# FFN tail rework: rounding on GpSimd, fp32 transposes of the rounded hidden rows, down projection in another PSUM bank, and one swap in the ps_a schedule

A Trainium2 kernel in raw Bass, reviewed for correctness before it was run.

## The reference

~~~python
import numpy as np
import jax
import jax.numpy as jnp
def _softmax(x, axis=-1):
    return jax.nn.softmax(x, axis=axis)
def _gelu(x):
    return jax.nn.gelu(x, approximate=True)
def _silu(x):
    return jax.nn.silu(x)
def _sigmoid(x):
    return jax.nn.sigmoid(x)
def _layernorm(x, axis=-1, eps=1e-05):
    m = jnp.mean(x, axis=axis, keepdims=True)
    v = jnp.var(x, axis=axis, keepdims=True)
    return (x - m) / jnp.sqrt(v + eps)
def _scatter_add(tgt, idx, src, axis=0):
    return tgt.at[idx].add(src)
def _segment_sum(src, seg, n):
    return jax.ops.segment_sum(src, seg, n)
kernel_name = 'mk_xattn_ffn_d1_seqx_r8_3dfa0d'
def setup_inputs(seed: int=0):
    np.random.seed(seed)
    _w = jnp.asarray
    def _rec_inputs():
        import jax
        import jax.numpy as jnp
        _rk = jax.random.key(seed)
        x = 7.22e-05 + 1 * jax.random.normal(jax.random.fold_in(_rk, 1), (8, 128, 256), jnp.float32)
        _lenS = 128 - jax.random.randint(jax.random.fold_in(_rk, 7), (8,), 0, max(1, 128 // 4) + 1, jnp.int32)
        _lenS2 = 128 - jax.random.randint(jax.random.fold_in(_rk, 8), (8,), 0, max(1, 128 // 4) + 1, jnp.int32)
        _ctx_2048P = jax.random.normal(jax.random.fold_in(_rk, 11), (8, 16, 256), jnp.float32)
        _ctx_2048c = jax.random.dirichlet(jax.random.fold_in(_rk, 511), 0.3 * jnp.ones((16,), jnp.float32), (8, 128))
        _ctx_2048t = jnp.einsum('bsk,bkd->bsd', _ctx_2048c, _ctx_2048P)
        _ctx_2048t = _ctx_2048t * jax.lax.rsqrt(jnp.mean(jnp.square(_ctx_2048t)) + 1e-12) * 0.953939
        ctx_2048 = 4.13588e-05 + 0.999923 * (_ctx_2048t + 0.3 * jax.random.normal(jax.random.fold_in(_rk, 611), (8, 128, 256), jnp.float32))
        _validS = jnp.arange(128)[None, :] < _lenS[:, None]
        _validS2 = jnp.arange(128)[None, :] < _lenS2[:, None]
        _causal = jnp.tril(jnp.ones((128, 128), dtype=bool))
        mask_SxS2_bc0 = jnp.logical_not(jnp.broadcast_to(_validS2[0:1, :], (128, 128)))
        mask_BxS2_bk0 = jnp.logical_not(jnp.broadcast_to(_validS2[:, :], (8, 128)))
        return (x, ctx_2048, mask_SxS2_bc0, mask_BxS2_bk0)
    x, ctx_2048, mask_SxS2_bc0, mask_BxS2_bk0 = _rec_inputs()
    def _L0_xattn_setup():
        import jax, jax.numpy as jnp
        import numpy as np
        B, LQ, LKV = (4, 128, 128)
        HID, H, G = (256, 32, 8)
        HD = HID // H
        HPG = H // G
        key = jax.random.key(seed)
        ks = jax.random.split(key, 10)
        s = 0.02
        inp = {'X': jax.random.normal(ks[0], (B, LQ, HID), jnp.float32), 'encoder_output': jax.random.normal(ks[1], (B, LKV, HID), jnp.float32), 'causal_mask': jnp.triu(jnp.ones((LQ, LKV), bool), 1), 'padding_mask': jnp.zeros((B, LKV), bool).at[B // 2:, LKV - LKV // 4:].set(True), 'Wq': jax.random.normal(ks[2], (HID, HID), jnp.float32) * s, 'bq': jnp.zeros((HID,), jnp.float32), 'Wk': jax.random.normal(ks[3], (G * HD, HID), jnp.float32) * s, 'bk': jnp.zeros((G * HD,), jnp.float32), 'Wv': jax.random.normal(ks[4], (G * HD, HID), jnp.float32) * s, 'bv': jnp.zeros((G * HD,), jnp.float32), 'Wo': jax.random.normal(ks[5], (HID, HID), jnp.float32) * s, 'bo': jnp.zeros((HID,), jnp.float32)}
        return inp
    _L0_xattn_all = _L0_xattn_setup()
    _L0_xattn_in = {k: v for k, v in _L0_xattn_all.items() if k in ('Wq', 'bq', 'Wk', 'bk', 'Wv', 'bv', 'Wo', 'bo')}
    del _L0_xattn_all
    def _L0_ffn_setup():
        import jax, jax.numpy as jnp
        import numpy as np
        EPS = 1e-05
        RMS_EPS = 1e-06
        def activation_quant(x, num_bits=8):
            qn = -2 ** (num_bits - 1)
            qp = 2 ** (num_bits - 1) - 1
            xf = x.astype(jnp.float32)
            s = qp / jnp.clip(jnp.max(jnp.abs(xf), axis=-1, keepdims=True), EPS, None)
            return (jnp.clip(jnp.round(xf * s), qn, qp) / s).astype(x.dtype)
        def weight_quant(w):
            wf = w.astype(jnp.float32)
            s = 1.0 / jnp.clip(jnp.mean(jnp.abs(wf)), EPS, None)
            return (jnp.clip(jnp.round(wf * s), -1.0, 1.0) / s).astype(w.dtype)
        def bit_linear(x, w):
            qx = x + jax.lax.stop_gradient(activation_quant(x) - x)
            qw = w + jax.lax.stop_gradient(weight_quant(w) - w)
            return jnp.einsum('bsh,oh->bso', qx, qw)
        def rms_norm(x, weight, eps=RMS_EPS):
            xf = x.astype(jnp.float32)
            var = jnp.mean(xf * xf, axis=-1, keepdims=True)
            return weight * (xf * jax.lax.rsqrt(var + eps)).astype(x.dtype)
        key = jax.random.key(seed)
        k1, k2, k3, k4 = jax.random.split(key, 4)
        B, S, H, I = (2, 256, 256, 1024)
        scale = 1.0 / np.sqrt(H)
        return {'x': jax.random.normal(k1, (B, S, H), dtype=jnp.float32), 'w_gate': jax.random.normal(k2, (I, H), dtype=jnp.float32) * scale, 'w_up': jax.random.normal(k3, (I, H), dtype=jnp.float32) * scale, 'w_down': jax.random.normal(k4, (H, I), dtype=jnp.float32) * (1.0 / np.sqrt(I)), 'ln_weight': jnp.ones((I,), dtype=jnp.float32)}
    _L0_ffn_all = _L0_ffn_setup()
    _L0_ffn_in = {k: v for k, v in _L0_ffn_all.items() if k in ('w_gate', 'w_up', 'w_down', 'ln_weight')}
    del _L0_ffn_all
    return {'x': x, 'ctx_2048': ctx_2048, 'mask_SxS2_bc0': mask_SxS2_bc0, 'mask_BxS2_bk0': mask_BxS2_bk0, 'L0_xattn_Wq': _L0_xattn_in['Wq'], 'L0_xattn_bq': _L0_xattn_in['bq'], 'L0_xattn_Wk': _L0_xattn_in['Wk'], 'L0_xattn_bk': _L0_xattn_in['bk'], 'L0_xattn_Wv': _L0_xattn_in['Wv'], 'L0_xattn_bv': _L0_xattn_in['bv'], 'L0_xattn_Wo': _L0_xattn_in['Wo'], 'L0_xattn_bo': _L0_xattn_in['bo'], 'L0_ffn_w_gate': _L0_ffn_in['w_gate'], 'L0_ffn_w_up': _L0_ffn_in['w_up'], 'L0_ffn_w_down': _L0_ffn_in['w_down'], 'L0_ffn_ln_weight': _L0_ffn_in['ln_weight']}
def reference(x, ctx_2048, mask_SxS2_bc0, mask_BxS2_bk0, L0_xattn_Wq, L0_xattn_bq, L0_xattn_Wk, L0_xattn_bk, L0_xattn_Wv, L0_xattn_bv, L0_xattn_Wo, L0_xattn_bo, L0_ffn_w_gate, L0_ffn_w_up, L0_ffn_w_down, L0_ffn_ln_weight):
    import jax
    import jax.numpy as jnp
    def _L0_xattn_ref(X, encoder_output, causal_mask, padding_mask, Wq, bq, Wk, bk, Wv, bv, Wo, bo):
        import jax, jax.numpy as jnp
        import numpy as np
        B, LQ, LKV = (4, 128, 128)
        HID, H, G = (256, 32, 8)
        HD = HID // H
        HPG = H // G
        b = X.shape[0]
        q = X @ Wq.T + bq
        k = encoder_output @ Wk.T + bk
        v = encoder_output @ Wv.T + bv
        q = q.reshape(b, LQ, G, HPG, HD).transpose(0, 2, 3, 1, 4)
        k = k.reshape(b, LKV, G, HD).transpose(0, 2, 1, 3)
        v = v.reshape(b, LKV, G, HD).transpose(0, 2, 1, 3)
        scores = jnp.einsum('bgrqd,bgkd->bgrqk', q, k) / jnp.sqrt(jnp.float32(HD))
        scores = jnp.where(causal_mask[None, None, None, :, :], -jnp.inf, scores)
        scores = jnp.where(padding_mask[:, None, None, None, :], -jnp.inf, scores)
        w = jax.nn.softmax(scores, axis=-1)
        out = jnp.einsum('bgrqk,bgkd->bgrqd', w, v)
        out = out.reshape(b, H, LQ, HD).transpose(0, 2, 1, 3).reshape(b, LQ, HID)
        return out @ Wo.T + bo
    def _L0_ffn_ref(x, w_gate, w_up, w_down, ln_weight):
        import jax, jax.numpy as jnp
        import numpy as np
        EPS = 1e-05
        RMS_EPS = 1e-06
        def activation_quant(x, num_bits=8):
            qn = -2 ** (num_bits - 1)
            qp = 2 ** (num_bits - 1) - 1
            xf = x.astype(jnp.float32)
            s = qp / jnp.clip(jnp.max(jnp.abs(xf), axis=-1, keepdims=True), EPS, None)
            return (jnp.clip(jnp.round(xf * s), qn, qp) / s).astype(x.dtype)
        def weight_quant(w):
            wf = w.astype(jnp.float32)
            s = 1.0 / jnp.clip(jnp.mean(jnp.abs(wf)), EPS, None)
            return (jnp.clip(jnp.round(wf * s), -1.0, 1.0) / s).astype(w.dtype)
        def bit_linear(x, w):
            qx = x + jax.lax.stop_gradient(activation_quant(x) - x)
            qw = w + jax.lax.stop_gradient(weight_quant(w) - w)
            return jnp.einsum('bsh,oh->bso', qx, qw)
        def rms_norm(x, weight, eps=RMS_EPS):
            xf = x.astype(jnp.float32)
            var = jnp.mean(xf * xf, axis=-1, keepdims=True)
            return weight * (xf * jax.lax.rsqrt(var + eps)).astype(x.dtype)
        h = jax.nn.silu(bit_linear(x, w_gate)) * bit_linear(x, w_up)
        h = rms_norm(h, ln_weight)
        return bit_linear(h, w_down)
    x = x + _L0_xattn_ref(_layernorm(x, axis=-1), ctx_2048, mask_SxS2_bc0, mask_BxS2_bk0, L0_xattn_Wq, L0_xattn_bq, L0_xattn_Wk, L0_xattn_bk, L0_xattn_Wv, L0_xattn_bv, L0_xattn_Wo, L0_xattn_bo)
    x = x + _L0_ffn_ref(_layernorm(x, axis=-1), L0_ffn_w_gate, L0_ffn_w_up, L0_ffn_w_down, L0_ffn_ln_weight)
    return x
_drawn_inputs = setup_inputs
def setup_inputs(seed=0):
    import zlib
    import numpy as np
    out = dict(_drawn_inputs(seed))
    spreads = {'L0_xattn_bq': (0.0, 0.757),
     'L0_xattn_bk': (0.0, 0.8),
     'L0_xattn_bv': (0.0, 0.1),
     'L0_xattn_bo': (0.0, 0.1),
     'L0_ffn_ln_weight': (1.0, 0.2)}
    factors = {'L0_xattn_Wq': 5.245, 'L0_xattn_Wk': 5.151}
    for name, (base, spread) in spreads.items():
        noise = np.random.default_rng([zlib.crc32(name.encode()), seed]).standard_normal(out[name].shape)
        drawn = base * np.exp(spread * noise) if base else spread * noise
        out[name] = jnp.asarray(drawn.astype(out[name].dtype))
    for name, factor in factors.items():
        out[name] = (out[name] * factor).astype(out[name].dtype)
    return out
~~~

## The kernel before

This version passed the check below.

Parts that the change does not touch are left out, as marked.

~~~python
from contextlib import ExitStack
import concourse.bass as bass
from concourse import mybir
ALU = mybir.AluOpType
ACT = mybir.ActivationFunctionType
F32 = mybir.dt.float32
BF16 = mybir.dt.bfloat16
F16 = mybir.dt.float16
U8 = mybir.dt.uint8
AX_X = mybir.AxisListType.X
P = 128
HD = 8
NJ = 4
NHH = 2
NR = 4
Q = 32
BIG = -float(2 ** 100)
MROW = 24
MSCALE = 256.0
ROUND = 12582912.0
LN_EPS, RMS_EPS, QEPS = 1e-5, 1e-6, 1e-5
QP = 127.0
OFF = 3
NBUF = 3
def xattn_ffn(nc, x, ctx_in, causal, padding, wq, bq, wk, bk, wv, bv, wo, bo, wg, wu, wd, lnw, out):
    B, S, H = x.shape
    I = wg.shape[0]
    KB = H // P
    IB = I // P
    HALF = 512
    NC = I // HALF
    NG = NHH * NJ
    PL = NHH * NR
    SC = float(HD) ** -0.5
    assert S == P and NG * NR * HD == H and PL == 8
    with ExitStack() as ctx:
        def sb(name, shape, dt):
            return ctx.enter_context(nc.sbuf_tensor(name, shape, dt))
        def sem(name):
            return ctx.enter_context(nc.semaphore(name))
        ps_max = ctx.enter_context(nc.psum_tensor("ps_max", [P, 2, HALF], F32))
        ps_exp = ctx.enter_context(nc.psum_tensor("ps_exp", [P, 2, HALF], F32))
        ps_pv = ctx.enter_context(nc.psum_tensor("ps_pv", [P, 2, HALF], F32))
        ps_a = ctx.enter_context(nc.psum_tensor("ps_a", [P, HALF], F32))
        ps_b = ctx.enter_context(nc.psum_tensor("ps_b", [P, HALF], F32))
        X = sb("X", [P, B, H], F32)
        C = sb("C", [P, B, H], F32)
# ... lines 48 to 84 left out
        QA = sb("QA", [P, NBUF, PL, P], F16)
        KZ = sb("KZ", [P, NBUF, NHH, NJ, P], F16)
        V = sb("V", [P, B, NG, Q], F32)
# ... lines 88 to 90 left out
        PT = sb("PT", [P, 8, HALF], F32)
        OT = sb("OT", [P, NHH, HALF], F32)
        rden = sb("rden", [P, 2, NR, NJ], F32)
        at = sb("at", [P, 2, H], F32)
        atT = sb("atT", [P, KB, P], F32)
        X1 = sb("X1", [P, B, H], F32)
        bn2 = sb("bn2", [P, B, 6], F32)
        mv2 = sb("mv2", [P, B, 2], F32)
# ... lines 99 to 101 left out
        amx = sb("amx", [P, B], F32)
        sx = sb("sx", [P, B], F32)
        rsx = sb("rsx", [P, B], F32)
        xy = sb("xy", [P, 2, H], F32)
        xq = sb("xq", [P, B, H], BF16)
        wsum = sb("wsum", [P, 3], F32)
        wmean = sb("wmean", [P, 3], F32)
        wscale = sb("wscale", [P, 3], F32)
        junk = sb("junk", [P, IB * H], BF16)
        wg_q = sb("wg_q", [P, IB, H], BF16)
        wu_q = sb("wu_q", [P, IB, H], BF16)
        wd_q = sb("wd_q", [P, KB, I], BF16)
        wgT = sb("wgT", [P, KB, I], BF16)
        wuT = sb("wuT", [P, KB, I], BF16)
        wdT = sb("wdT", [P, IB, H], BF16)
        sg_gate = sb("sg_gate", [P, B], F32)
        su_up = sb("su_up", [P, B], F32)
        su_sq = sb("su_sq", [P, B], F32)
        xqT = sb("xqT", [P, 2, KB, P], BF16)
        sil = sb("sil", [P, 2, HALF], F32)
        hh_, hw, hy = (raw[:, :].rearrange("p (n i) -> p n i", n=2) for raw in (wg_raw, wu_raw, wd_raw))
        hq = sb("hq", [P, 2, I], BF16)
        hqT = sb("hqT", [P, 2, IB, P], BF16)
        ssq = sb("ssq", [P, B], F32)
        hmx = sb("hmx", [P, B], F32)
        sm = sb("sm", [P, B, 8], F32)
        Y = sb("Y", [P, B, H], F32)
        in_x0, in_x, in_c0, in_c = sem("in_x0"), sem("in_x"), sem("in_c0"), sem("in_c")
        in_x1, in_c1, in_wq, in_wkv, in_wo, in_bias, in_mask, in_bo = (sem(n) for n in ("in_x1", "in_c1", "in_wq", "in_wkv", "in_wo", "in_bias", "in_mask", "in_bo"))
        in_ffn = [sem(f"in_ffn{n}") for n in range(3)]
        in_lnw = sem("in_lnw")
        consts = sem("consts")
        bufs = sem("bufs")
        vz, v_ones = sem("vz"), sem("v_ones")
        kz_clear = sem("kz_clear")
        pool_step = sem("pool_step")
        dve_step = sem("dve_step")
        act_step = sem("act_step")
        cmask = sem("cmask")
        w_tr = sem("w_tr")
        w_ev = sem("w_ev")
        mask_ready = sem("mask_ready")
        stats1 = sem("stats1")
# ... lines 145 to 151 left out
        a_full, a_free = sem("a_full"), sem("a_free")
        b_full, b_free = sem("b_full"), sem("b_free")
        k_split, q_split = sem("k_split"), sem("q_split")
        max_full, max_read = sem("max_full"), sem("max_read")
        m_half = sem("m_half")
        m_land = [sem("m_land0"), sem("m_land1")]
        exp_full, exp_done = sem("exp_full"), sem("exp_done")
        pv_full, pv_read = sem("pv_full"), sem("pv_read")
        stats2 = sem("stats2")
        xq_ready = sem("xq_ready")
        abs_done = sem("abs_done")
        wsc_ready = sem("wsc_ready")
        w_quant = sem("w_quant")
        t_full = sem("t_full")
        t_act, t_dve = sem("t_act"), sem("t_dve")
        x_full, x_free = sem("x_full"), sem("x_free")
        g_full, sil_done, u_read = sem("g_full"), sem("sil_done"), sem("u_read")
        h_done = sem("h_done")
        ssq_done = sem("ssq_done")
        sh_ready = sem("sh_ready")
        pw_in, pw_out = sem("pw_in"), sem("pw_out")
        hy_done = sem("hy_done")
        hq_done = sem("hq_done")
        ht_full, ht_free = sem("ht_full"), sem("ht_free")
        o_full, o_free = sem("o_full"), sem("o_free")
        out_done = sem("out_done")
        SLOTS = range(-2, B + 4)
        b_use = {}
        for t in SLOTS:
            for kind, b in (("m", t - 1), ("at", t - 3), ("n0", t - 2), ("o", t - 3), ("n1", t - 2)):
                if 0 <= b < B:
                    b_use[kind, b] = len(b_use)
        A_AT = {(-2, 1): ("xc", 0), (-2, 3): ("proj", 0), (-1, 1): ("kt", 0), (-1, 3): ("qt", 0),
                (0, 0): ("xc", 1), (0, 2): ("proj", 1), (0, 4): ("kt", 1),
                (0, 5): ("xc", 2), (0, 6): ("proj", 2), (0, 7): ("qt", 1)}
        for t in range(1, B):
            A_AT.update({(t, i): (kind, f) for i, kind, f in
                         ((1, "xc", t + 2), (3, "proj", t + 2), (4, "kt", t + 1), (6, "qt", t + 1)) if f < B})
        a_uses = {use: n for n, (_, use) in enumerate(sorted(A_AT.items()))}
        def a_use(kind, f):
            return a_uses[kind, f]
        WP = 1024
        NWP = 3 * IB * H // WP
        def wpart(n, quantised=False):
            k, c = divmod(n, NWP // 3)
            cols = slice(WP * c, WP * c + WP)
            if quantised:
                return (wg_q, wu_q, wd_q)[k][:, :, :].rearrange("p a b -> p (a b)")[:, cols]
            return (wg_raw, wu_raw, wd_raw)[k][:, cols]
        def w_slot(n):
            return WSLOT + (NWP - 1) * n // NWP
        WSLOT = 2
        STEPS = [(t, i) for t in SLOTS for i in range(8)]
        LAST_EXP = (B + 1, OFF + 1)
        HEAD = [s for s in STEPS if s <= LAST_EXP]
        CUTS = [(B + 1, 7), (B + 2, 4), (B + 2, 7), STEPS[-1]]
        PERIODS = range(B + 4)
        def tail(n):
            if n >= len(CUTS):
                return []
            return [s for s in STEPS if (CUTS[n - 1] if n else LAST_EXP) < s <= CUTS[n]]
        ABS_STEP = {(0, 2): 0, (0, 4): 1, (0, 7): 2}
        TR_STEP = {(B - 1, 1): 0, (B - 1, 2): 1, (B - 1, 4): 2, (B - 1, 5): 3, (B, 1): 4, (B, 2): 5}
        a_h = ps_a[:, :].bitcast(F16)
        b_h = ps_b[:, :].bitcast(F16)
        block = ctx.enter_context(nc.Block())
        @block.sync
        def _(sp):
# ... lines 220 to 235 left out
            for b in range(B):
                sp.wait_ge(b_free, b_use["m", b] + 1)
                sp.dma_start(QA[MROW:P:Q, b % NBUF, :, :],
                             mT[:, b % 2, :]).then_inc(m_land[b % 2], 16)
            for n in range(B):
                sp.wait_ge(o_free, n + 1)
                sp.dma_start(out[n, :, :], Y[:, n, :]).then_inc(out_done, 16)
            sp.wait_ge(out_done, 16 * B)
        @block.gpsimd
        def _(pool):
            g = nc.gpsimd
            steps = [0]
            def after(ins):
                steps[0] += 1
                ins.then_inc(pool_step, 1)
                pool.wait_ge(pool_step, steps[0])
            g.memset(id_f[:, :], 0.0).then_inc(pool_step, 1)
            g.memset(id_h[:, :], 0.0).then_inc(pool_step, 1)
            g.memset(id_b[:, :], 0.0).then_inc(pool_step, 1)
            steps[0] = 3
            pool.wait_ge(pool_step, 3)
            for m in (id_f, id_h, id_b):
                g.affine_select(out=m[:, :], in_=m[:, :], compare_op=ALU.not_equal, fill=1.0, base=0,
                                pattern=[[-1, P]], channel_multiplier=1).then_inc(consts, 1)
            g.memset(ones_f[:, :], 1.0).then_inc(consts, 1)
            g.memset(neg_half[:, :], -0.5).then_inc(consts, 1)
            def norm1_scale(b):
                pool.wait_ge(stats1, b + 1)
                if b == 0:
                    pool.wait_ge(consts, 5)
                after(g.tensor_scalar(var1[:, b:b + 1], mv1[:, b, 1:2], LN_EPS, None, ALU.add))
                g.tensor_tensor(rs1[:, b:b + 1], var1[:, b:b + 1], neg_half[:, 0:1], ALU.pow).then_inc(rs1_ready, 1)
            def residual_bias(f):
                if f == 0:
                    pool.wait_ge(in_bo, 16)
                g.tensor_tensor(xb[:, f, :], X[:, f, :], bo_bc[:, :], ALU.add).then_inc(xb_ready, 1)
            def split_k(f):
                pool.wait_ge(a_free, a_use("proj", f) + 1)
                if f >= 2:
                    pool.wait_ge(a_full, a_use("kt", f - 2) + 1)
                dst = k_st[:, f % 2, :, :, :].rearrange("p a j s -> p (a j) s")
                src = kf[:, f % 2, :].rearrange("p (n d) -> p n d", d=HD)
# ... lines 278 to 280 left out
            def split_q(f, h):
                if f >= 2:
                    pool.wait_ge(a_full, a_use("qt", f - 2) + 1)
                dst = q_st[:, f % 2, NR * h:NR * h + NR, :, :]
                src = qf[:, f % 2, P * h:P * h + P].rearrange("p (j r d) -> p r j d", j=NJ, r=NR)
# ... lines 286 to 288 left out
            def half_max(b):
                pool.wait_ge(max_read, 8 * b + 8)
                if b >= 2:
                    pool.wait_ge(b_full, b_use["m", b - 2] + 1)
                g.tensor_scalar(mh[:, b % 2, :], mx[:, b % 2, :, :].rearrange("p j n -> p (j n)"),
                                1.0 / MSCALE, None, ALU.mult).then_inc(m_half, 1)
            def norm2_scale(b):
                pool.wait_ge(stats2, b + 1)
                after(g.tensor_scalar(var2[:, b:b + 1], mv2[:, b, 1:2], LN_EPS, None, ALU.add))
                g.tensor_tensor(rs2[:, b:b + 1], var2[:, b:b + 1], neg_half[:, 0:1], ALU.pow).then_inc(rs2_ready, 1)
            def round_w(n):
                if n == 0:
                    pool.wait_ge(wsc_ready, 1)
                k = n // (NWP // 3)
                g.tensor_scalar(wpart(n), wpart(n), wscale[:, k:k + 1], ROUND, ALU.mult, ALU.add).then_inc(w_round, 1)
            def ternary_w(n):
                pool.wait_ge(w_clip, n + 1)
                g.tensor_scalar(wpart(n, True), wpart(n), 1.0, -ROUND, ALU.mult, ALU.add).then_inc(w_quant, 1)
            def step(t, i):
                f = t + 1
# ... lines 309 to 333 left out
            g.memset(k_st[:, :, :, :, :].rearrange("p a b c d -> p (a b c d)").bitcast(F32), 0.0).then_inc(bufs, 1)
            pool.wait_ge(bufs, 2)
            for n in range(2):
                g.memset(k_st[:, n, :, :, MROW:MROW + 1], -MSCALE).then_inc(bufs, 1)
            pool.wait_ge(bufs, 4)
            g.memset(V[:, :, :, :].rearrange("p a b c -> p (a b c)"), 0.0).then_inc(vz, 1)
            pool.wait_ge(vz, 1)
            g.memset(V[:, :, :, HD:HD + 1], 1.0).then_inc(v_ones, 1)
            norm1_scale(1)
            g.dma_start(bo_bc[:, :], bo.partition_broadcast(P)).then_inc(in_bo, 16)
            for t, i in HEAD:
                step(t, i)
            def weigh(n):
                pool.wait_ge(u_read, NC * n + NC)
                if n == 0:
                    pool.wait_ge(in_lnw, 16)
                if n >= 2:
                    pool.wait_ge(hy_done, n - 1)
                g.tensor_tensor(hw[:, n % 2, :], hh_[:, n % 2, :], lnw_bc[:, :], ALU.mult).then_inc(hw_done, 1)
            def power(n):
                pool.wait_ge(pw_in, n + 1)
                g.tensor_tensor(sm[:, n, 1:2], sm[:, n, 0:1], neg_half[:, 0:1], ALU.pow).then_inc(pw_out, 1)
            def integers_h(n):
                pool.wait_ge(hy_done, n + 1)
                if n >= 2:
                    pool.wait_ge(ht_full, n - 1)
                g.tensor_scalar(hq[:, n % 2, :], hy[:, n % 2, :], 1.0, -ROUND, ALU.mult, ALU.add).then_inc(hq_done, 1)
            for n in PERIODS:
                for t, i in tail(n):
                    step(t, i)
                if 0 <= n - 1 < B:
                    power(n - 1)
                if 0 <= n - 2 < B:
                    integers_h(n - 2)
                if n < B:
                    weigh(n)
        @block.scalar
        def _(act):
            a = nc.scalar
            act.dma_start(wq_raw[:, :, :], wq.rearrange("(o p) h -> p o h", p=P)).then_inc(in_wq, 16)
            act.dma_start(wkv_raw[0:P // 2, :], wk).then_inc(in_wkv, 16)
            act.dma_start(wkv_raw[P // 2:P, :], wv).then_inc(in_wkv, 16)
            act.wait_ge(w_tr, 1)
            a.activation(wqT[:, :, :].rearrange("p a b -> p (a b)"), ps_max[:, 0, :], ACT.Copy).then_inc(w_ev, 1)
            def evac_wkv():
                act.wait_ge(w_tr, 2)
                a.activation(wkvT[:, :, :].rearrange("p a b -> p (a b)"), ps_max[:, 1, 0:KB * P], ACT.Copy).then_inc(w_ev, 1)
            def evac_xc(f):
                act.wait_ge(a_full, a_use("xc", f) + 1)
                a.activation(xcT[:, :, :].rearrange("p a b -> p (a b)"), ps_a[:, :], ACT.Copy).then_inc(a_free, 1)
            def evac_q(f):
                act.wait_ge(a_full, a_use("qt", f) + 1)
                if f >= NBUF:
                    act.wait_ge(exp_full, 8 * (f - NBUF) + 8)
                a.activation(QA[:, f % NBUF, :, :].rearrange("p a b -> p (a b)"), a_h, ACT.Copy).then_inc(a_free, 1)
            def exp_bank(e):
                act.wait_ge(exp_full, e + 1)
                if e >= 8:
                    act.wait_ge(pv_full, (e - 8) // 4 + 1)
                a.activation(PT[:, e % 8, :], ps_exp[:, e % 2, :], ACT.Exp, scale=SC).then_inc(exp_done, 1)
            def evac_o(u):
                act.wait_ge(pv_full, u + 1)
                if u >= 2:
                    act.wait_ge(b_full, b_use[("n0", "n1")[u % 2], u // 2 - 1] + 1)
                a.activation(OT[:, u % 2, :], ps_pv[:, u % 2, :], ACT.Copy).then_inc(pv_read, 1)
            def evac_at(b):
                act.wait_ge(b_full, b_use["at", b] + 1)
                a.activation(atT[:, :, :].rearrange("p a b -> p (a b)"), ps_b[:, 0:KB * P], ACT.Copy).then_inc(b_free, 1)
            def evac_m(b):
                act.wait_ge(b_full, b_use["m", b] + 1)
                if b == WSLOT - 1:
                    act.wait_ge(wsc_ready, 1)
                if b >= 2:
                    act.wait_ge(m_land[b % 2], 16 * (b // 2))
                a.activation(mT[:, b % 2, :], b_h[0:NJ * PL, 0:P], ACT.Copy).then_inc(b_free, 1)
            def abs_sum(k):
                act.wait_ge(in_ffn[k], 16)
                if k:
                    act.wait_ge(abs_done, k)
                a.activation(junk[:, :], (wg_raw, wu_raw, wd_raw)[k][:, :], ACT.Abs,
                             accum_out=wsum[:, k:k + 1]).then_inc(abs_done, 1)
            def evac_wT(n):
                act.wait_ge(t_full, 2 * n + 1)
                dst = (wgT[:, 0, :], wuT[:, 0, :], wdT[:, 0:IB // 2, :].rearrange("p a b -> p (a b)"))[n]
                a.activation(dst, ps_a[:, :].bitcast(BF16), ACT.Copy).then_inc(t_act, 1)
            def step(t, i):
                kind, f = A_AT.get((t, i), (None, None))
                if kind == "xc":
                    evac_xc(f)
                    if f == 0:
# ... lines 424 to 430 left out
                if (e - 2) % 4 == 3 and 0 <= u < 2 * B:
                    evac_o(u)
                if kind == "qt":
                    evac_q(f)
                if i == 2 and 0 <= t - 3 < B:
                    evac_at(t - 3)
                if TR_STEP.get((t, i), 1) % 2 == 0:
                    evac_wT(TR_STEP[t, i] // 2)
                if t == -1 and i == 5:
                    act.wait_ge(w_tr, 3)
                    a.activation(woT[:, :, :].rearrange("p a b -> p (a b)"), ps_exp[:, 0, :], ACT.Copy).then_inc(w_ev, 1)
                if (t, i) in ABS_STEP:
                    abs_sum(ABS_STEP[t, i])
            for t, i in HEAD:
                step(t, i)
            def silu(n, c):
                k = NC * n + c
                act.wait_ge(g_full, k + 1)
                if k >= 2:
                    act.wait_ge(u_read, k - 1)
                a.activation(sil[:, k % 2, :], ps_max[:, k % 2, :], ACT.Silu, scale=sg_gate[:, n:n + 1]).then_inc(sil_done, 1)
            def square(n):
                act.wait_ge(u_read, NC * n + NC)
                act.wait_ge(abs_done, 3 + n)
                a.activation(junk[:, 0:I], hh_[:, n % 2, :], ACT.Square, accum_out=ssq[:, n:n + 1]).then_inc(abs_done, 1)
            def round_h(n):
                act.wait_ge(sh_ready, n + 1)
                if n >= 2:
                    act.wait_ge(hq_done, n - 1)
                a.activation(hy[:, n % 2, :], hw[:, n % 2, :], ACT.Copy, scale=sm[:, n, 4:5], bias=ROUND).then_inc(hy_done, 1)
            def evac_h(n):
                act.wait_ge(ht_full, n + 1)
                a.activation(hqT[:, n % 2, :, :].rearrange("p a b -> p (a b)"), ps_pv[:, 0, :].bitcast(BF16),
                             ACT.Copy).then_inc(ht_free, 1)
            for n in PERIODS:
                for t, i in tail(n):
                    step(t, i)
                if n < B:
                    silu(n, 0)
                    silu(n, 1)
                if 0 <= n - 2 < B:
                    round_h(n - 2)
                if n < B:
                    square(n)
                if 0 <= n - 3 < B:
                    evac_h(n - 3)
        @block.vector
        def _(dve):
            v = nc.vector
            steps = [0]
            def after(ins):
                steps[0] += 1
                ins.then_inc(dve_step, 1)
                dve.wait_ge(dve_step, steps[0])
            def stats_x(b):
                after(v.bn_stats(bn1[:, b, :], X[:, b, :]))
                v.bn_aggr(mv1[:, b, :], bn1[:, b, :]).then_inc(stats1, 1)
            def norm1(f):
                dve.wait_ge(rs1_ready, f + 1)
                if f >= 2:
                    dve.wait_ge(a_full, a_use("xc", f - 2) + 1)
                v.tensor_scalar(xn[:, f % 2, :], X[:, f, :], mv1[:, f, 0:1], rs1[:, f:f + 1],
                                ALU.subtract, ALU.mult).then_inc(xn_ready, 1)
            dve.wait_ge(in_x0, 16)
            stats_x(0)
# ... lines 496 to 505 left out
            def query_mask():
                dve.wait_ge(in_mask, 48)
                after(v.tensor_scalar(causal_b[:, :], causal_u8[:, :], BIG, None, ALU.mult))
                v.tensor_scalar(pad_b[:, :], pad_u8[:, :], BIG, None, ALU.mult).then_inc(cmask, 1)
                v.scalar_tensor_tensor(mask_q[:, :, :], padrow_u8[:, :, :], BIG,
                                       causal_b[:, :].unsqueeze(1).to_broadcast([P, B, P]), ALU.mult, ALU.add).then_inc(mask_ready, 1)
            def first_split_q():
                dve.wait_ge(bufs, 4)
                dst = q_st[:, 0, NR:2 * NR, :, :]
                src = qf[:, 0, P:2 * P].rearrange("p (j r d) -> p r j d", j=NJ, r=NR)
                dve.wait_ge(a_free, a_use("proj", 0) + 1)
                after(v.tensor_copy(dst[:, :, :, 0:HD], src))
                v.tensor_copy(dst[:, :, :, HD:2 * HD], dst[:, :, :, 0:HD])
                v.tensor_tensor(dst[:, :, :, 2 * HD:3 * HD], src, dst[:, :, :, 0:HD], ALU.subtract).then_inc(q_split, 1)
            def key_mask():
                dve.wait_ge(w_tr, 4)
                after(v.tensor_copy(mask_t[:, :], ps_exp[:, 1, :].bitcast(BF16)[:, 0:P + B]))
                v.tensor_tensor(mask_k[:, :, :], mask_t[:, 0:P].unsqueeze(1).to_broadcast([P, B, P]),
                                mask_t[:, P:P + B].unsqueeze(2).to_broadcast([P, B, P]), ALU.add).then_inc(mask_ready, 1)
            def max_bank(n):
                b, pl = n // 8, n % 8
# ... lines 527 to 530 left out
            def weight_scales():
                dve.wait_ge(b_full, b_use["m", WSLOT - 1] + 1)
                after(v.tensor_scalar(wmean[:, :], ps_b[:, 256:259], 1.0 / (I * H), QEPS, ALU.mult, ALU.max))
                v.reciprocal(wscale[:, :], wmean[:, :]).then_inc(wsc_ready, 1)
            def normalise(b, h):
                dve.wait_ge(b_full, b_use[("n0", "n1")[h], b] + 1)
                src = ps_b[:, :].rearrange("p (r j c) -> p r j c", r=NR, j=NJ)
                after(v.reciprocal(rden[:, h, :, :], src[:, :, :, HD]))
                v.tensor_tensor(at[:, b % 2, P * h:P * h + P].rearrange("p (j r d) -> p r j d", j=NJ, r=NR),
                                src[:, :, :, 0:HD],
                                rden[:, h, :, :].unsqueeze(3).to_broadcast([P, NR, NJ, HD]), ALU.mult).then_inc(b_free, 1)
            def evac_proj(f):
                dve.wait_ge(a_full, a_use("proj", f) + 1)
                if f >= 2:
                    dve.wait_ge(q_split, 2 * (f - 1))
                    dve.wait_ge(k_split, f - 1)
                v.tensor_tensor(kf[:, f % 2, :], ps_a[:, H:H + P // 2], bkv_bc[:, 0:P // 2], ALU.add)
                v.tensor_tensor(V[:, f, :, 0:HD], ps_a[:, H + P // 2:H + P].rearrange("p (n d) -> p n d", d=HD),
                                bkv_bc[:, P // 2:P].rearrange("p (n d) -> p n d", d=HD), ALU.add)
                v.tensor_tensor(qf[:, f % 2, :], ps_a[:, 0:H], bq_bc[:, :], ALU.add).then_inc(a_free, 1)
            def evac_k(f):
                dve.wait_ge(a_full, a_use("kt", f) + 1)
# ... lines 553 to 559 left out
            def residual(b):
                dve.wait_ge(b_full, b_use["o", b] + 1)
                dve.wait_ge(xb_ready, b + 1)
                v.tensor_tensor(X1[:, b, :], ps_b[:, 0:H], xb[:, b, :], ALU.add).then_inc(b_free, 1)
                dve.wait_ge(b_free, b_use["o", b] + 1)
                after(v.bn_stats(bn2[:, b, :], X1[:, b, :]))
                v.bn_aggr(mv2[:, b, :], bn2[:, b, :]).then_inc(stats2, 1)
            def quant_x(b):
# ... lines 568 to 573 left out
                after(v.tensor_scalar(xy[:, b % 2, :], y, rsx[:, b:b + 1], ROUND, ALU.mult, ALU.add))
                v.tensor_scalar(xq[:, b, :], xy[:, b % 2, :], ROUND, None, ALU.subtract).then_inc(xq_ready, 1)
            def clip_w(n):
                dve.wait_ge(w_round, n + 1)
                v.tensor_scalar(wpart(n), wpart(n), ROUND - 1.0, ROUND + 1.0, ALU.max, ALU.min).then_inc(w_clip, 1)
            def evac_wT(n):
                dve.wait_ge(t_full, 2 * n + 2)
# ... lines 581 to 623 left out
            def scales(b0, b1):
                after(v.tensor_scalar(sg_gate[:, b0:b1], sx[:, b0:b1], wmean[:, 0:1], None, ALU.mult))
                after(v.tensor_scalar(su_up[:, b0:b1], sx[:, b0:b1], wmean[:, 1:2], None, ALU.mult))
                after(v.scalar_tensor_tensor(su_sq[:, b0:b1], su_up[:, b0:b1], 1.0 / I, su_up[:, b0:b1], ALU.mult, ALU.mult))
            def evac_xq(n):
                dve.wait_ge(x_full, n + 1)
                v.tensor_copy(xqT[:, n % 2, :, :].rearrange("p a b -> p (a b)"),
                              ps_a[:, :].bitcast(BF16)[:, 0:KB * P]).then_inc(x_free, 1)
            def gate_up(n, c):
                k = NC * n + c
                dve.wait_ge(sil_done, k + 1)
                if c == 0 and n >= 2:
                    dve.wait_ge(abs_done, 3 + n - 1)
                    dve.wait_ge(hw_done, n - 1)
                v.tensor_tensor(hh_[:, n % 2, HALF * c:HALF * c + HALF], ps_exp[:, k % 2, :], sil[:, k % 2, :],
                                ALU.mult).then_inc(u_read, 1)
            def h_max(n):
                dve.wait_ge(hw_done, n + 1)
                v.tensor_reduce(hmx[:, n:n + 1], hw[:, n % 2, :], AX_X, ALU.max, apply_absolute_value=True).then_inc(h_done, 1)
            def mean_square(n):
                dve.wait_ge(abs_done, 3 + n + 1)
                v.tensor_scalar(sm[:, n, 0:1], ssq[:, n:n + 1], su_sq[:, n:n + 1], RMS_EPS, ALU.mult, ALU.add).then_inc(pw_in, 1)
            def scale_h(n):
                s = lambda k: sm[:, n, k:k + 1]
                dve.wait_ge(pw_out, n + 1)
                v.tensor_scalar(s(2), su_up[:, n:n + 1], s(1), None, ALU.mult).then_inc(h_done, 1)
                dve.wait_ge(h_done, 2 * n + 2)
                after(v.tensor_scalar(s(5), hmx[:, n:n + 1], s(2), QEPS, ALU.mult, ALU.max))
                after(v.reciprocal(s(3), s(5)))
                v.tensor_scalar(s(4), s(3), s(2), QP, ALU.mult, ALU.mult).then_inc(sh_ready, 1)
                after(v.tensor_scalar(s(6), s(5), wmean[:, 2:3], 1.0 / QP, ALU.mult, ALU.mult))
            def result(n):
                dve.wait_ge(o_full, n + 1)
                v.scalar_tensor_tensor(Y[:, n, :], ps_pv[:, 1, 0:H], sm[:, n, 6:7], X1[:, n, :], ALU.mult, ALU.add).then_inc(o_free, 1)
            scales(0, B - 2)
            for n in PERIODS:
                for t, i in tail(n):
                    step(t, i)
                if n == len(CUTS):
                    scales(B - 2, B)
                if n == 0:
                    evac_xq(0)
                if n + 1 < B:
                    evac_xq(n + 1)
                if n < B:
                    gate_up(n, 0)
                    gate_up(n, 1)
                if 0 <= n - 1 < B:
                    mean_square(n - 1)
                    h_max(n - 1)
                    scale_h(n - 1)
                if 0 <= n - 4:
                    result(n - 4)
        @block.tensor
        def _(pe):
            T = nc.tensor
            mm = nc.tensor.matmul
            pe.wait_ge(consts, 5)
            pe.wait_ge(in_wq, 16)
            for o in range(KB):
                for k in range(KB):
                    last = T.transpose(ps_max[:, 0, H * k + P * o:H * k + P * o + P], wq_raw[:, o, P * k:P * k + P], id_f[:, :])
            last.then_inc(w_tr, 1)
            def wkv_T():
                pe.wait_ge(in_wkv, 32)
                for k in range(KB):
                    last = T.transpose(ps_max[:, 1, P * k:P * k + P], wkv_raw[:, P * k:P * k + P], id_f[:, :])
                last.then_inc(w_tr, 1)
            def xc_T(f):
                if f:
                    pe.wait_ge(a_free, a_use("xc", f))
                pe.wait_ge(xn_ready, f + 1)
                if f <= 2:
# ... lines 697 to 702 left out
            def project(f):
                pe.wait_ge(a_free, a_use("proj", f))
                if f == 0:
                    pe.wait_ge(w_ev, 2)
# ... lines 707 to 717 left out
            def q_T(f):
                pe.wait_ge(a_free, a_use("qt", f))
                pe.wait_ge(q_split, 2 * f + 2)
                for n in range(PL):
                    last = T.transpose(a_h[:, P * n:P * n + P], q_st[:, f % 2, n, :, :].rearrange("p j s -> p (j s)"), id_h[:, :])
                last.then_inc(a_full, 1)
            def b_ready(kind, b):
                if b_use[kind, b]:
                    pe.wait_ge(b_free, b_use[kind, b])
            def m_T(b):
                b_ready("m", b)
# ... lines 729 to 750 left out
            def max_scores(n):
                b, pl = n // 8, n % 8
                bf = b % NBUF
                if pl == 0:
                    pe.wait_ge(a_free, a_use("qt", b) + 1)
                if n >= 2:
                    pe.wait_ge(max_read, n - 1)
# ... lines 758 to 782 left out
            def ternary_T(m):
                n, k = divmod(m, 2)
                if m == 0:
                    pe.wait_ge(a_free, len(a_uses))
                elif k == 1:
                    pe.wait_ge(t_act, n + 1)
# ... lines 789 to 801 left out
            def step(t, i):
# ... lines 803 to 837 left out
                if t == -1 and i == 5:
# ... lines 839 to 845 left out
                    tb = ps_exp[:, 1, :].bitcast(BF16)
                    T.transpose(tb[:, 0:P], causal_b[:, :], id_b[:, :])
                    T.transpose(tb[:, P:P + B], pad_b[:, :], id_b[0:B, 0:B]).then_inc(w_tr, 1)
                if (t, i) in TR_STEP:
                    ternary_T(TR_STEP[t, i])
            for t, i in HEAD:
                step(t, i)
            def xq_T(n):
# ... lines 854 to 858 left out
                for k in range(KB):
                    last = T.transpose(ps_a[:, :].bitcast(BF16)[:, P * k:P * k + P], xq[:, n, P * k:P * k + P], id_b[:, :])
                last.then_inc(x_full, 1)
            def gate_up(n, c):
                k = NC * n + c
                if c == 0:
                    pe.wait_ge(x_free, n + 1)
                if k >= 2:
                    pe.wait_ge(u_read, k - 1)
                if n == 0:
                    pe.wait_ge(t_act, 3)
                    pe.wait_ge(t_dve, 3)
                    pe.wait_ge(max_read, 8 * B)
                    pe.wait_ge(exp_done, 8 * B)
                cols = slice(HALF * c, HALF * c + HALF)
                for kb in range(KB):
                    mm(ps_max[:, k % 2, :], xqT[:, n % 2, kb, :], wgT[:, kb, cols], start=(kb == 0), stop=(kb == KB - 1))
                for kb in range(KB):
                    last = mm(ps_exp[:, k % 2, :], xqT[:, n % 2, kb, :], wuT[:, kb, cols], start=(kb == 0), stop=(kb == KB - 1))
                last.then_inc(g_full, 1)
            def h_T(n):
                pe.wait_ge(hq_done, n + 1)
                if n:
                    pe.wait_ge(ht_free, n)
                for i in range(IB):
                    last = T.transpose(ps_pv[:, 0, :].bitcast(BF16)[:, P * i:P * i + P], hq[:, n % 2, P * i:P * i + P], id_b[:, :])
                last.then_inc(ht_full, 1)
            def down(n):
                pe.wait_ge(ht_free, n + 1)
                if n:
                    pe.wait_ge(o_free, n)
                for i in range(IB):
                    last = mm(ps_pv[:, 1, 0:H], hqT[:, n % 2, i, :], wdT[:, i, :], start=(i == 0), stop=(i == IB - 1))
                last.then_inc(o_full, 1)
            for n in PERIODS:
                for t, i in tail(n):
                    step(t, i)
                if n == 0:
                    xq_T(0)
                if n + 1 < B:
                    xq_T(n + 1)
                if n < B:
                    gate_up(n, 0)
                    gate_up(n, 1)
                if 0 <= n - 4:
                    down(n - 4)
                if 0 <= n - 3 < B:
                    h_T(n - 3)
_INS = ["x", "ctx_2048", "mask_SxS2_bc0", "mask_BxS2_bk0", "L0_xattn_Wq", "L0_xattn_bq", "L0_xattn_Wk", "L0_xattn_bk",
        "L0_xattn_Wv", "L0_xattn_bv", "L0_xattn_Wo", "L0_xattn_bo", "L0_ffn_w_gate", "L0_ffn_w_up", "L0_ffn_w_down",
        "L0_ffn_ln_weight"]
def kernel(**inputs):
    import numpy as _np
    import concourse.bacc as _bacc
# ... lines 913 to 916 left out
    for name in _INS:
        a = _np.ascontiguousarray(inputs[name])
        arrays[f"in_{name}"] = a
        args.append(nc.dram_tensor(f"in_{name}", a.shape, _mybir.dt.from_np(a.dtype), kind="ExternalInput").ap())
    o = nc.dram_tensor("out_0", inputs["x"].shape, _mybir.dt.float32, kind="ExternalOutput").ap()
# ... lines 922 to 925 left out
~~~

## The change

The change shortens the per-batch FFN chain. GpSimd now adds the rounding constant to the scaled hidden rows and also forms `su_up * rstd`. TensorE transposes those fp32 rows straight into both `ps_pv` banks, and ScalarE subtracts the constant while it evacuates them to bf16, so the `hq` buffer and its pass disappear. The down projection moves to `ps_b`, which is idle once attention is over. In the warm-up slot, the query transpose of batch 1 now comes before the projection of batch 2.

~~~diff
--- before.py
+++ after.py
@@ -119,9 +119,8 @@
         su_sq = sb("su_sq", [P, B], F32)
         xqT = sb("xqT", [P, 2, KB, P], BF16)
         sil = sb("sil", [P, 2, HALF], F32)
         hh_, hw, hy = (raw[:, :].rearrange("p (n i) -> p n i", n=2) for raw in (wg_raw, wu_raw, wd_raw))
-        hq = sb("hq", [P, 2, I], BF16)
         hqT = sb("hqT", [P, 2, IB, P], BF16)
         ssq = sb("ssq", [P, B], F32)
         hmx = sb("hmx", [P, B], F32)
         sm = sb("sm", [P, B, 8], F32)
@@ -170,9 +169,8 @@
         ssq_done = sem("ssq_done")
         sh_ready = sem("sh_ready")
         pw_in, pw_out = sem("pw_in"), sem("pw_out")
         hy_done = sem("hy_done")
-        hq_done = sem("hq_done")
         ht_full, ht_free = sem("ht_full"), sem("ht_free")
         o_full, o_free = sem("o_full"), sem("o_free")
         out_done = sem("out_done")
         SLOTS = range(-2, B + 4)
@@ -182,9 +180,9 @@
                 if 0 <= b < B:
                     b_use[kind, b] = len(b_use)
         A_AT = {(-2, 1): ("xc", 0), (-2, 3): ("proj", 0), (-1, 1): ("kt", 0), (-1, 3): ("qt", 0),
                 (0, 0): ("xc", 1), (0, 2): ("proj", 1), (0, 4): ("kt", 1),
-                (0, 5): ("xc", 2), (0, 6): ("proj", 2), (0, 7): ("qt", 1)}
+                (0, 5): ("xc", 2), (0, 6): ("qt", 1), (0, 7): ("proj", 2)}
         for t in range(1, B):
             A_AT.update({(t, i): (kind, f) for i, kind, f in
                          ((1, "xc", t + 2), (3, "proj", t + 2), (4, "kt", t + 1), (6, "qt", t + 1)) if f < B})
         a_uses = {use: n for n, (_, use) in enumerate(sorted(A_AT.items()))}
@@ -351,21 +349,22 @@
                     pool.wait_ge(hy_done, n - 1)
                 g.tensor_tensor(hw[:, n % 2, :], hh_[:, n % 2, :], lnw_bc[:, :], ALU.mult).then_inc(hw_done, 1)
             def power(n):
                 pool.wait_ge(pw_in, n + 1)
-                g.tensor_tensor(sm[:, n, 1:2], sm[:, n, 0:1], neg_half[:, 0:1], ALU.pow).then_inc(pw_out, 1)
-            def integers_h(n):
-                pool.wait_ge(hy_done, n + 1)
+                after(g.tensor_tensor(sm[:, n, 1:2], sm[:, n, 0:1], neg_half[:, 0:1], ALU.pow))
+                g.tensor_tensor(sm[:, n, 2:3], su_up[:, n:n + 1], sm[:, n, 1:2], ALU.mult).then_inc(pw_out, 1)
+            def round_h(n):
+                pool.wait_ge(sh_ready, n + 1)
                 if n >= 2:
                     pool.wait_ge(ht_full, n - 1)
-                g.tensor_scalar(hq[:, n % 2, :], hy[:, n % 2, :], 1.0, -ROUND, ALU.mult, ALU.add).then_inc(hq_done, 1)
+                g.tensor_scalar(hy[:, n % 2, :], hw[:, n % 2, :], sm[:, n, 4:5], ROUND, ALU.mult, ALU.add).then_inc(hy_done, 1)
             for n in PERIODS:
                 for t, i in tail(n):
                     step(t, i)
                 if 0 <= n - 1 < B:
                     power(n - 1)
                 if 0 <= n - 2 < B:
-                    integers_h(n - 2)
+                    round_h(n - 2)
                 if n < B:
                     weigh(n)
         @block.scalar
         def _(act):
@@ -452,25 +451,18 @@
             def square(n):
                 act.wait_ge(u_read, NC * n + NC)
                 act.wait_ge(abs_done, 3 + n)
                 a.activation(junk[:, 0:I], hh_[:, n % 2, :], ACT.Square, accum_out=ssq[:, n:n + 1]).then_inc(abs_done, 1)
-            def round_h(n):
-                act.wait_ge(sh_ready, n + 1)
-                if n >= 2:
-                    act.wait_ge(hq_done, n - 1)
-                a.activation(hy[:, n % 2, :], hw[:, n % 2, :], ACT.Copy, scale=sm[:, n, 4:5], bias=ROUND).then_inc(hy_done, 1)
             def evac_h(n):
                 act.wait_ge(ht_full, n + 1)
-                a.activation(hqT[:, n % 2, :, :].rearrange("p a b -> p (a b)"), ps_pv[:, 0, :].bitcast(BF16),
-                             ACT.Copy).then_inc(ht_free, 1)
+                a.activation(hqT[:, n % 2, :, :].rearrange("p a b -> p (a b)"),
+                             ps_pv[:, :, :].rearrange("p a b -> p (a b)"), ACT.Copy, bias=-ROUND).then_inc(ht_free, 1)
             for n in PERIODS:
                 for t, i in tail(n):
                     step(t, i)
                 if n < B:
                     silu(n, 0)
                     silu(n, 1)
-                if 0 <= n - 2 < B:
-                    round_h(n - 2)
                 if n < B:
                     square(n)
                 if 0 <= n - 3 < B:
                     evac_h(n - 3)
@@ -645,17 +637,16 @@
                 v.tensor_scalar(sm[:, n, 0:1], ssq[:, n:n + 1], su_sq[:, n:n + 1], RMS_EPS, ALU.mult, ALU.add).then_inc(pw_in, 1)
             def scale_h(n):
                 s = lambda k: sm[:, n, k:k + 1]
                 dve.wait_ge(pw_out, n + 1)
-                v.tensor_scalar(s(2), su_up[:, n:n + 1], s(1), None, ALU.mult).then_inc(h_done, 1)
-                dve.wait_ge(h_done, 2 * n + 2)
+                dve.wait_ge(h_done, n + 1)
                 after(v.tensor_scalar(s(5), hmx[:, n:n + 1], s(2), QEPS, ALU.mult, ALU.max))
                 after(v.reciprocal(s(3), s(5)))
                 v.tensor_scalar(s(4), s(3), s(2), QP, ALU.mult, ALU.mult).then_inc(sh_ready, 1)
                 after(v.tensor_scalar(s(6), s(5), wmean[:, 2:3], 1.0 / QP, ALU.mult, ALU.mult))
             def result(n):
                 dve.wait_ge(o_full, n + 1)
-                v.scalar_tensor_tensor(Y[:, n, :], ps_pv[:, 1, 0:H], sm[:, n, 6:7], X1[:, n, :], ALU.mult, ALU.add).then_inc(o_free, 1)
+                v.scalar_tensor_tensor(Y[:, n, :], ps_b[:, 0:H], sm[:, n, 6:7], X1[:, n, :], ALU.mult, ALU.add).then_inc(o_free, 1)
             scales(0, B - 2)
             for n in PERIODS:
                 for t, i in tail(n):
                     step(t, i)
@@ -876,20 +867,23 @@
                 for kb in range(KB):
                     last = mm(ps_exp[:, k % 2, :], xqT[:, n % 2, kb, :], wuT[:, kb, cols], start=(kb == 0), stop=(kb == KB - 1))
                 last.then_inc(g_full, 1)
             def h_T(n):
-                pe.wait_ge(hq_done, n + 1)
+                pe.wait_ge(hy_done, n + 1)
                 if n:
                     pe.wait_ge(ht_free, n)
                 for i in range(IB):
-                    last = T.transpose(ps_pv[:, 0, :].bitcast(BF16)[:, P * i:P * i + P], hq[:, n % 2, P * i:P * i + P], id_b[:, :])
+                    col = P * (i % (IB // 2))
+                    last = T.transpose(ps_pv[:, i // (IB // 2), col:col + P], hy[:, n % 2, P * i:P * i + P], id_f[:, :])
                 last.then_inc(ht_full, 1)
             def down(n):
                 pe.wait_ge(ht_free, n + 1)
                 if n:
                     pe.wait_ge(o_free, n)
+                else:
+                    pe.wait_ge(b_free, len(b_use))
                 for i in range(IB):
-                    last = mm(ps_pv[:, 1, 0:H], hqT[:, n % 2, i, :], wdT[:, i, :], start=(i == 0), stop=(i == IB - 1))
+                    last = mm(ps_b[:, 0:H], hqT[:, n % 2, i, :], wdT[:, i, :], start=(i == 0), stop=(i == IB - 1))
                 last.then_inc(o_full, 1)
             for n in PERIODS:
                 for t, i in tail(n):
                     step(t, i)
~~~

## The check

The check is the build for the chip, then a run in the instruction-level simulator with its race detector on. The run must end, and the outputs must be finite and agree with the reference within bounds. The ways it can end:

A. it passes
B. a data race: two accesses to the same memory (SBUF, PSUM or DRAM) that nothing orders, a PSUM bank conflict among them
C. a semaphore race: a wait that different increments can meet, or an increment or clear that is not ordered with a wait and can change what the wait sees
D. deadlock or hang: instructions wait on each other for ever, whether the build finds the cycle, the simulator stops, or the run times out
E. NaN or inf turns up in an output or on the way
F. wrong values: finite, but they differ from the reference by more than the check allows
G. a read of memory that was never written or still holds another tile's data, or an access out of bounds
H. the build refuses the kernel: no space, an operand or instruction that the hardware rules do not allow, or a check of the builder such as low-precision accumulation
I. the chip stops the program with an error

## The review, before the run

Taken in order of risk, with B=8, I=1024, IB=8.

**ps_pv, now both banks.** `h_T(n)` writes blocks at `i // 4` and `128*(i % 4)`, so each bank gets four 128-column blocks. Flattened, block i starts at 128·i, which matches `hqT`.
- For n≥1, `pe.wait_ge(ht_free, n)` waits until `evac_h(n-1)` has read both banks.
- For n=0 the last attention readers are the `evac_o` calls on ScalarE, issued before `square(0)`. The chain is `abs_done` 4, `pw_in`, `pw_out`, `sh_ready`, `hy_done`, then PE. It covers bank 1 as well as bank 0.
- A ScalarE read spanning two banks is allowed. The Trainium skill's page on advanced engine details says one instruction may read several PSUM banks.

**ps_b for `down`.** `down(0)` waits `b_free >= len(b_use)`. The increments are B each from `evac_m`, `evac_at` and `residual`, plus 2B from `normalise`: 40, equal to `len(b_use)`. PE's tail steps all precede period 4. Later trips wait `o_free >= n`, raised by `result(n-1)`, which now reads `ps_b`.

**hy (aliases wd_raw).** Pool's own `ternary_w` was the last reader of `wd_raw`, and it is earlier in Pool's order. `round_h(n)` for n≥2 waits `ht_full >= n-1`, so `h_T(n-2)` has finished with that half. `h_T(n)` waits `hy_done >= n+1`.

**hw.** `round_h(n)` reads what Pool's `weigh(n)` wrote. The order runs through `hw_done`, `h_max` and `sh_ready`. `weigh(n)` waits `hy_done >= n-1`, raised by `round_h(n-2)` just before it in Pool's stream.

**hqT.** `evac_h(n)` waits `ht_full >= n+1`. PE issues `down(n-1)` before `h_T(n)`, so `down(n-2)` is done with that half.

**sm and su_up.** The power result is followed by `after`, so the product reads a landed value. `su_up` is written by DVE before `mean_square(n)` raises `pw_in`. Columns 6 and 7 come from `scales` in period 4, while `mean_square(6)` runs in period 7. DVE reads `s(2)` after `pw_out >= n+1`.

**h_done.** The increment on `s(2)` is gone, leaving one per `h_max`. The wait is now `n + 1`, which matches.

**Deadlock in the periods.** Pool period m needs `sh_ready` m-1 (DVE period m-1) and `ht_full` m-3 (PE period m-1). PE's `h_T(m-4)` needs `round_h(m-4)` from Pool period m-2. `down(m-4)` needs `evac_h(m-4)` from ACT period m-1. These four edges all point backwards.

**A_AT swap.** The uses become xc2=7, qt1=8, proj2=9, computed from the one table. `project(2)` waits `a_free` 9, which includes `evac_xc(2)`, so `xcT` is ready. `xc_T(3)` waits 10, so `xcT` is not overwritten early. `q_T(1)` needs `q_split` 4, which depends on proj 1, not proj 2. Later slots already place qt at step 6, so Pool's usual order can serve it.

**Numerics.** ROUND + integer fits fp32's 24 bits. An fp32 transpose by `id_f` is exact. `bias=-ROUND` returns integers within ±127, exact in bf16. `ACT.Copy` with an immediate bias was already used, and Pool's pointer-plus-immediate `tensor_scalar` matches `round_w`.

**Build.** Transpose input, identity and output are all fp32. SBUF use falls by `hq`, and one semaphore goes. No remaining use of either name is visible.

The least trusted place is the A_AT swap, because parts of the `step` bodies are not shown. A special case for t=0 on Pool could make `q_T(1)` wait too early. The table-driven waits and the later slots argue against that.

Chances: A 87, B 4, C 1, D 3, E 0.5, F 2, G 0.5, H 2, I 0.

Forecast: A.

## The result

The version passed the check.

## An earlier try

An earlier version of this change failed with a data race:

~~~text
RaceCondition: Single-core race (core 0)
WRITE(wu_raw) without proper synchronization with prior op READ(wu_raw) which is Pool instruction #157, but this WRITE is only synchronized with Pool instructions through #155.
Prior Instruction I-376 :  PL TensorScalarPtr wait:S[sh_ready]>=1 out=[dt.float32@wd_raw_set:[[2048, 128], [1, 1024]]] in=[dt.float32@wu_raw_set:[[2048, 128], [1, 1024]], dt.float32@sm_set+4:[[64, 128], [1, 1]], 12582912] op0=AluOpType.mult reverse0=False op1=AluOpType.add reverse1=False apply_transpose=False is_tensor_scalar_addr=False is_scalar_tensor_tensor=False is_tensor_tensor_scan=False negate_second_output=False  update:S[hy_done]++1
Current Instruction I-378 :  PL TensorTensor wait:S[u_read]>=6 out=[dt.float32@wu_raw_set:[[2048, 128], [1, 1024]]] in=[dt.float32@wg_raw_set:[[2048, 128], [1, 1024]], dt.float32@lnw_bc_set:[[1024, 128], [1, 1024]]] op=AluOpType.mult  update:S[hw_done]++1
~~~

From that version to this one:

~~~diff
--- before.py
+++ after.py
@@ -339,18 +339,20 @@
             g.memset(V[:, :, :, HD:HD + 1], 1.0).then_inc(v_ones, 1)
             norm1_scale(1)
             g.dma_start(bo_bc[:, :], bo.partition_broadcast(P)).then_inc(in_bo, 16)
             for t, i in HEAD:
                 step(t, i)
             def weigh(n):
                 pool.wait_ge(u_read, NC * n + NC)
                 if n == 0:
                     pool.wait_ge(in_lnw, 16)
+                if n >= 2:
+                    pool.wait_ge(hy_done, n - 1)
                 g.tensor_tensor(hw[:, n % 2, :], hh_[:, n % 2, :], lnw_bc[:, :], ALU.mult).then_inc(hw_done, 1)
             def power(n):
                 pool.wait_ge(pw_in, n + 1)
                 after(g.tensor_tensor(sm[:, n, 1:2], sm[:, n, 0:1], neg_half[:, 0:1], ALU.pow))
                 g.tensor_tensor(sm[:, n, 2:3], su_up[:, n:n + 1], sm[:, n, 1:2], ALU.mult).then_inc(pw_out, 1)
             def round_h(n):
                 pool.wait_ge(sh_ready, n + 1)
                 if n >= 2:
                     pool.wait_ge(ht_full, n - 1)
~~~

## Why

**`weigh` after `round_h`, the place a run decides.** In Pool's period n the order is `power(n - 1)`, `round_h(n - 2)`, `weigh(n)`. `round_h(n - 2)` reads `hw[:, (n - 2) % 2, :]`, and `weigh(n)` writes the same half. The earlier try left out `if n >= 2: pool.wait_ge(hy_done, n - 1)` in `weigh`, and the detector stopped it. The prior instruction waits `sh_ready>=1`, which is `round_h(0)`. The current one waits `u_read>=6`, and NC·n + NC = 6 gives `weigh(2)`. Both are Pool instructions on `wu_raw`, the buffer under `hw`. Being next to each other in one engine's stream was not enough. With the line back, `weigh(2)` waits for `hy_done` 1, which `round_h(0)` raises on completion.

When ScalarE did this rounding, the wait was a cross-engine one. After the move to Pool it looks redundant, and the earlier try shows that it is not.

**The same kind of pair inside `power`.** The second instruction reads `sm[:, n, 1:2]`, which the first wrote. `after(...)` makes Pool wait on `pool_step` between them. Without it this would be a read after a write on one engine with no wait (not run).

**`hw` and `hy`.** `round_h(n)` reads what `weigh(n)` wrote. The order runs over `hw_done`, `h_max(n)` and `sh_ready`. For n≥2 it overwrites a half of `hy` only after `ht_full >= n - 1`, so `h_T(n - 2)` has read it. For n=0, `sh_ready` goes back to `gate_up(0)` on TensorE, which waits `t_act` 3 and `t_dve` 3. The ternary weights had therefore been transposed by then.

**`h_done`.** `scale_h` no longer increments it, so each batch gives one increment. The wait became `n + 1`. Kept at `2*n + 2`, `scale_h(0)` would stand on VectorE before `h_max(1)` in the same queue and wait for that later increment: a hang (not run).

**PSUM.** Eight fp32 blocks of 128 columns are 1024 words per partition, which fills both 2 KiB banks of `ps_pv`. `h_T(n)` waits `ht_free` n, so `evac_h(n - 1)` has read both. The down projection had to leave bank 1. TensorE issues `down(n - 4)` just before `h_T(n - 3)`, and nothing there waits for `result` to read the product. Left in place, the transpose could overwrite it (not run).

In `ps_b`, `down(0)` waits `b_free >= len(b_use)`. There are five uses per batch, 40 in all. `evac_m`, `evac_at` and `residual` raise 8 each and `normalise` 16. Later trips wait `o_free`. No run shows whether another chain would have ordered `down(0)` without that line.

**Numbers.** ROUND is 1.5·2^23, where fp32 steps are 1, so `hy` holds ROUND plus the rounded integer. `hy` and `id_f` are fp32, and `bias=-ROUND` is applied before the bf16 write, where integers up to 127 are exact. A bf16 copy before the subtraction would lose them, since bf16 steps are 65536 there (not run).

**`A_AT`.** The waits are computed from the table: `xc` 2, `qt` 1, `proj` 2 become uses 7, 8, 9. TensorE's shown waits let it start a use only when `a_free` has reached that use's number, so the count names finished uses in order.

**Not settled.** The `step` bodies and several waits are left out above. For the swap and for the last attention reads of `ps_pv`, the pass is the main evidence. Apart from `weigh`, no run shows which lines are indispensable.

## On a chip

The pass does not show that an fp32 transpose keeps all 24 bits of ROUND plus an integer on the real array, nor the accuracy of Pool's `pow` there; nothing shown settles either. For the waits between Pool instructions, the Trainium skill's GPSIMD page says that consecutive Pool instructions are no barrier between the Q7 cores, but the refused pair touches the same partitions in both instructions, so whether the chip would have misbehaved without the wait is open.

## The review in hindsight

The forecast was right. The step that decided it was following both ends of each `hw` half and finding a semaphore: "`weigh(n)` waits `hy_done >= n-1`, raised by `round_h(n-2)` just before it in Pool's stream." The earlier try shows that this wait separates the pass from a race. The recount of `h_done` and the sum of 40 for `b_free` were also worked from the code.

One step was weak. For `hy` the review wrote that `ternary_w` "was the last reader of `wd_raw`, and it is earlier in Pool's order". That takes program order on Pool as ordering, which is what the detector refused in the earlier try. The conclusion stands for another reason: `sh_ready` leads back through `gate_up(0)`, which waits `t_act` 3 and `t_dve` 3 for the transposed ternary weights. The old ScalarE version of `round_h` also waited `sh_ready` before its first write of this buffer.

## What to carry to other kernels

When a pass moves to another engine, redo the ordering of every buffer it reads or writes, including against neighbours on its new engine. A wait that now points back into the same queue may still be needed: the detector here refused an overwrite directly after a read, both on Pool, until the overwrite waited on the reader's semaphore. When an increment is dropped, recount every wait on that semaphore.
